# Second phase: turned, normalised rows go SBUF to SBUF instead of through a DRAM scratch tensor

A Trainium2 kernel in raw Bass, reviewed for correctness before it was run.

## The reference

~~~python
import numpy as np
import jax
import jax.numpy as jnp
def _softmax(x, axis=-1):
    return jax.nn.softmax(x, axis=axis)
def _gelu(x):
    return jax.nn.gelu(x, approximate=True)
def _silu(x):
    return jax.nn.silu(x)
def _sigmoid(x):
    return jax.nn.sigmoid(x)
def _layernorm(x, axis=-1, eps=1e-05):
    m = jnp.mean(x, axis=axis, keepdims=True)
    v = jnp.var(x, axis=axis, keepdims=True)
    return (x - m) / jnp.sqrt(v + eps)
def _scatter_add(tgt, idx, src, axis=0):
    return tgt.at[idx].add(src)
def _segment_sum(src, seg, n):
    return jax.ops.segment_sum(src, seg, n)
kernel_name = 'mk_seq_preln_d1_jaxref_r2_2a0788'
def setup_inputs(seed: int=0):
    np.random.seed(seed)
    _w = jnp.asarray
    def _L0_attn_setup():
        import jax, jax.numpy as jnp
        import numpy as np
        B, N, D = (2, 4096, 512)
        H, Dh = (16, 64)
        P = H * Dh
        EPS = 1e-06
        DECAY_BIAS_SHIFT = 2.0
        def _elu_plus_one(x):
            return jax.nn.elu(x) + 1.0
        def _ssd_scan(q, k, v, a, eps):
            qT = jnp.moveaxis(q, 2, 0)
            kT = jnp.moveaxis(k, 2, 0)
            vT = jnp.moveaxis(v, 2, 0)
            aT = jnp.moveaxis(a, 2, 0)
            Bb, Hh, _, Dk = q.shape
            Dv = v.shape[-1]
            S0 = jnp.zeros((Bb, Hh, Dk, Dv), q.dtype)
            z0 = jnp.zeros((Bb, Hh, Dk), q.dtype)
            def step(carry, inp):
                S, z = carry
                qt, kt, vt, at = inp
                S = at[..., None, None] * S + kt[..., :, None] * vt[..., None, :]
                z = at[..., None] * z + kt
                num = jnp.einsum('bhk,bhkv->bhv', qt, S)
                den = jnp.einsum('bhk,bhk->bh', qt, z) + eps
                return ((S, z), num / den[..., None])
            _, outT = jax.lax.scan(step, (S0, z0), (qT, kT, vT, aT))
            return jnp.moveaxis(outT, 0, 2)
        key = jax.random.key(seed)
        ks = jax.random.split(key, 7)
        s_in = 1.0 / np.sqrt(D)
        s_out = 1.0 / np.sqrt(P)
        return {'x': jax.random.normal(ks[0], (B, N, D), jnp.float32), 'Wq': jax.random.normal(ks[1], (D, P), jnp.float32) * s_in, 'Wk': jax.random.normal(ks[2], (D, P), jnp.float32) * s_in, 'Wv': jax.random.normal(ks[3], (D, P), jnp.float32) * s_in, 'Wo': jax.random.normal(ks[4], (P, D), jnp.float32) * s_out, 'Wa': jax.random.normal(ks[5], (D, H), jnp.float32) * s_in, 'ba': jnp.zeros((H,), jnp.float32)}
    _L0_attn_in = _L0_attn_setup()
    def _L0_ffn_setup():
        import jax, jax.numpy as jnp
        import numpy as np
        B, S, K, N = (8, 4096, 512, 512)
        key = jax.random.key(seed)
        k1, k2, k3, k4 = jax.random.split(key, 4)
        x = jax.random.normal(k1, (B, S, K), dtype=jnp.float32)
        CB = jnp.clip(jnp.round(jax.random.normal(k2, (N, K), dtype=jnp.float32) * 42.0), -127.0, 127.0)
        SCB = jax.random.uniform(k3, (N,), dtype=jnp.float32, minval=0.5, maxval=2.0)
        bias = jax.random.normal(k4, (N,), dtype=jnp.float32) * 0.02
        return {'x': x, 'CB': CB, 'SCB': SCB, 'bias': bias}
    _L0_ffn_in = _L0_ffn_setup()
    _d = {'L0_attn_x': _L0_attn_in['x'], 'L0_attn_Wq': _L0_attn_in['Wq'], 'L0_attn_Wk': _L0_attn_in['Wk'], 'L0_attn_Wv': _L0_attn_in['Wv'], 'L0_attn_Wo': _L0_attn_in['Wo'], 'L0_attn_Wa': _L0_attn_in['Wa'], 'L0_attn_ba': _L0_attn_in['ba'], 'L0_ffn_CB': _L0_ffn_in['CB'], 'L0_ffn_SCB': _L0_ffn_in['SCB'], 'L0_ffn_bias': _L0_ffn_in['bias']}
    _x0 = _d['L0_attn_x']
    _d['L0_attn_x'] = jax.random.normal(jax.random.fold_in(jax.random.key(seed), 1), (4, 2048, 512), dtype=_x0.dtype)
    del _x0
    return _d
def reference(L0_attn_x, L0_attn_Wq, L0_attn_Wk, L0_attn_Wv, L0_attn_Wo, L0_attn_Wa, L0_attn_ba, L0_ffn_CB, L0_ffn_SCB, L0_ffn_bias):
    def _L0_attn_ref(x, Wq, Wk, Wv, Wo, Wa, ba):
        import jax, jax.numpy as jnp
        import numpy as np
        B, N, D = (2, 4096, 512)
        H, Dh = (16, 64)
        P = H * Dh
        EPS = 1e-06
        DECAY_BIAS_SHIFT = 2.0
        def _elu_plus_one(x):
            return jax.nn.elu(x) + 1.0
        def _ssd_scan(q, k, v, a, eps):
            qT = jnp.moveaxis(q, 2, 0)
            kT = jnp.moveaxis(k, 2, 0)
            vT = jnp.moveaxis(v, 2, 0)
            aT = jnp.moveaxis(a, 2, 0)
            Bb, Hh, _, Dk = q.shape
            Dv = v.shape[-1]
            S0 = jnp.zeros((Bb, Hh, Dk, Dv), q.dtype)
            z0 = jnp.zeros((Bb, Hh, Dk), q.dtype)
            def step(carry, inp):
                S, z = carry
                qt, kt, vt, at = inp
                S = at[..., None, None] * S + kt[..., :, None] * vt[..., None, :]
                z = at[..., None] * z + kt
                num = jnp.einsum('bhk,bhkv->bhv', qt, S)
                den = jnp.einsum('bhk,bhk->bh', qt, z) + eps
                return ((S, z), num / den[..., None])
            _, outT = jax.lax.scan(step, (S0, z0), (qT, kT, vT, aT))
            return jnp.moveaxis(outT, 0, 2)
        b, n, _ = x.shape
        q = (x @ Wq).reshape(b, n, H, Dh).transpose(0, 2, 1, 3)
        k = (x @ Wk).reshape(b, n, H, Dh).transpose(0, 2, 1, 3)
        v = (x @ Wv).reshape(b, n, H, Dh).transpose(0, 2, 1, 3)
        q = _elu_plus_one(q)
        k = _elu_plus_one(k)
        a = jax.nn.sigmoid(x @ Wa + ba + DECAY_BIAS_SHIFT)
        a = a.transpose(0, 2, 1)
        out = _ssd_scan(q, k, v, a, EPS)
        out = out.transpose(0, 2, 1, 3).reshape(b, n, P)
        return out @ Wo
    def _L0_ffn_ref(x, CB, SCB, bias):
        import jax, jax.numpy as jnp
        import numpy as np
        B, S, K, N = (8, 4096, 512, 512)
        out = jnp.einsum('bsk,nk->bsn', x, CB)
        out = out * (SCB * (1.0 / 127.0)) + bias
        return out
    x = L0_attn_x
    x = x + _L0_attn_ref(_layernorm(x, axis=-1), L0_attn_Wq, L0_attn_Wk, L0_attn_Wv, L0_attn_Wo, L0_attn_Wa, L0_attn_ba)
    x = x + _L0_ffn_ref(_layernorm(x, axis=-1), L0_ffn_CB, L0_ffn_SCB, L0_ffn_bias)
    return x
_drawn_inputs = setup_inputs
def setup_inputs(seed=0):
    import zlib
    import numpy as np
    out = dict(_drawn_inputs(seed))
    spreads = {'L0_attn_ba': (0.0, 0.522)}
    factors = {'L0_attn_Wq': 3.791, 'L0_ffn_bias': 30.734}
    for name, (base, spread) in spreads.items():
        noise = np.random.default_rng([zlib.crc32(name.encode()), seed]).standard_normal(out[name].shape)
        drawn = base * np.exp(spread * noise) if base else spread * noise
        out[name] = jnp.asarray(drawn.astype(out[name].dtype))
    for name, factor in factors.items():
        out[name] = (out[name] * factor).astype(out[name].dtype)
    return out
~~~

## The kernel before

This version passed the check below.

Parts that the change does not touch are left out, as marked.

~~~python
import concourse.bass as bass
from concourse import mybir
from contextlib import ExitStack
def gated_linear_attention_block(
    nc: bass.Bass,
    x: bass.AP,
    xT: bass.AP,
    Wq: bass.AP,
    Wk: bass.AP,
    Wv: bass.AP,
    Wo: bass.AP,
    Wa: bass.AP,
    ba: bass.AP,
    CBT: bass.AP,
    SCB: bass.AP,
    bias: bass.AP,
    out: bass.AP,
):
    fp32 = mybir.dt.float32
    fp32r = mybir.dt.float32r
    ALU = mybir.AluOpType
    ACT = mybir.ActivationFunctionType
    B, N, DM = x.shape
    P = Wq.shape[1]
    H = Wa.shape[1]
    DH = P // H
    E = DH + 1
    C = 128
    L = C // 2
    NC = B * N // C
    CB_ = N // C
    KT = DM // 128
    PT = P // 128
    U = 512
    NP = P // U
    NU = 3 * NP
    QT = U // (2 * C)
    NQ = PT // QT
    HU = U // DH
    GH = 4
    HH = 2 * GH
    GR = 32
    LN_EPS = 1e-5
    DEN_EPS = 1e-6
    SHIFT = 2.0
    FIRST, LAST = 4, NC - 4
    PE_FIRST, PE_LAST = 2, NC - 2
    x_rows = x.rearrange("b n d -> (b n) d")
    out_rows = out.rearrange("b n d -> (b n) d")
    xT_rows = xT.rearrange("q d c -> (q d) c")
    SQ = 32
    x1_cols = nc.dram_tensor("x1_cols", [NC, C * DM], fp32).ap()
    attn_cols = nc.dram_tensor("attn_cols", [NC, C * P], fp32).ap()
    decay_rows = nc.dram_tensor("decay_rows", [NC // 2, 4 * GR * L], fp32).ap()
    product_rows = nc.dram_tensor("product_rows", [NC, H * C], fp32).ap()
    norm_rows = nc.dram_tensor("norm_rows", [C, 4], fp32).ap()
    def slab(u):
        w = (Wq, Wk, Wv)[u * U // P]
        c = u * U % P
        return w[:, c:c + U].rearrange("(k p) n -> p k n", p=128)
    def row(eng, n):
        if isinstance(n, int):
            return n * C
        at = eng.snap(n * C)
        eng.compute_val(at)
        return at
    def exists(n):
        return not isinstance(n, int) or 0 <= n < NC
    def wait(eng, sem, value):
        if value is not None:
            eng.wait_ge(sem, value)
    def counts(eng, i, per, offsets):
        found = {}
        for d in offsets:
            if isinstance(i, int):
                found[d] = per * (i + d + 1) if i + d >= 0 else None
            else:
                found[d] = eng.snap(per * (i + d + 1))
                eng.compute_val(found[d])
        return found
    def steps(eng, step, first, last, looped=(FIRST, LAST)):
        for i in range(first, looped[0]):
            step(i, i // 2, i % 2)
        with eng.Fori(looped[0] // 2, looped[1] // 2) as r:
            for b in range(2):
                step(2 * r + b, r, b)
        for i in range(looped[1], last):
            step(i, i // 2, i % 2)
    with ExitStack() as ctx:
        def sb(name, shape, dt=fp32):
            return ctx.enter_context(nc.sbuf_tensor(name, shape, dt))
        def pb(name, banks=1):
            return ctx.enter_context(nc.psum_tensor(name, [128, 512 * banks], fp32))
        def sem(name):
            return ctx.enter_context(nc.semaphore(name))
        w_hi = sb("w_hi", [128, NU, KT, U], fp32r)
        w_lo = sb("w_lo", [128, NU, KT, U], fp32r)
        xT_hi = sb("xT_hi", [128, KT, 2 * C], fp32r)
        xT_lo = sb("xT_lo", [128, KT, 2 * C], fp32r)
        bias_b = sb("bias_b", [128, DM])
        at_rows = [sb(f"at_rows{b}", [128, P]) for b in range(2)]
        x_in = [sb(f"x_in{b}", [128, DM]) for b in range(2)]
        wa_raw = sb("wa_raw", [128, KT, H])
        wa = sb("wa", [128, KT, GR])
        xt = [sb(f"xt{b}", [128, DM]) for b in range(2)]
        xT_in = sb("xT_in", [128, KT, 2 * C])
        norm_b = bias_b[:, :].rearrange("p (c s a) -> p a s c", s=2, a=2)
# ... lines 108 to 133 left out
        D = sb("D", [128, H, L])
        M = sb("M", [128, 2, HH, L])
        S = [sb(f"S{b}", [128, PT, E]) for b in range(2)]
# ... lines 137 to 157 left out
        fT_hi, fT_lo = ([w[:, 3, 2 + b, :].rearrange("p (j c) -> p j c", c=C) for b in range(2)] for w in (w_hi, w_lo))
        fT_in = [t.rearrange("p (j c) -> p j c", c=C) for t in pieces(kT, 2)]
        x1t = pieces(D, 2)
        x1 = [t[:, :] for t in relu_t]
        x1b = [t[:, :] for t in exp_t]
# ... lines 163 to 172 left out
        G = [pb(f"G{b}") for b in range(2)]
        SC = pb("SC", 2)
        NUM = pb("NUM", 2)
        DS = pb("DS", 2)
        W = GH * E
        ZC = 512 - L
        TF = SC[:, :].rearrange("p (a x) -> p a x", a=2)[:, :, 0:KT * L]
        Y = [DS[:, 512:1024], DS[:, 0:512]]
        F = [NUM[:, 512:1024], NUM[:, 0:512]]
# ... lines 182 to 226 left out
        exp_q_ready = [sem(f"exp_q_ready{u}") for u in range(NQ)]
        k_ready = [sem(f"k_ready{j}") for j in range(NP)]
        q_ready = [sem(f"q_ready{u}") for u in range(NQ)]
        kT_ready = sem("kT_ready")
        kT_copied = [sem(f"kT_copied{a}") for a in range(2)]
        v_ready = [sem(f"v_ready{j}") for j in range(NP)]
        z_ready = sem("z_ready")
        logits_ready = sem("logits_ready")
        exp_z_ready = sem("exp_z_ready")
        one_exp_ready = sem("one_exp_ready")
        a_ready = sem("a_ready")
        pT_ready = sem("pT_ready")
        decay_ready = sem("decay_ready")
        decay_stored = sem("decay_stored")
        abc_loaded = [sem(f"abc_loaded{r}") for r in range(2)]
        pbc_loaded = [sem(f"pbc_loaded{r}") for r in range(2)]
        pc_ready = sem("pc_ready")
        D_ready = [sem(f"D_ready{r}") for r in range(2)]
        vw_ready = [sem(f"vw_ready{r}") for r in range(2)]
        qs_ready = [sem(f"qs_ready{r}") for r in range(2)]
        scores_ready = sem("scores_ready")
        M_ready = [sem(f"M_ready{r}") for r in range(2)]
        inter_ready = [sem(f"inter_ready{r}") for r in range(2)]
        num_ready = [sem(f"num_ready{r}") for r in range(2)]
        num_copied = [sem(f"num_copied{r}") for r in range(2)]
        delta_ready = [sem(f"delta_ready{r}") for r in range(2)]
        mid_ready = [sem(f"mid_ready{r}") for r in range(2)]
        carry_ready = [sem(f"carry_ready{r}") for r in range(2)]
        mid_scaled = [sem(f"mid_scaled{r}") for r in range(2)]
        state_ready = [sem(f"state_ready{r}") for r in range(2)]
        den_ready = [sem(f"den_ready{r}") for r in range(2)]
        rden_ready = [sem(f"rden_ready{r}") for r in range(2)]
        num_normal = [sem(f"num_normal{r}") for r in range(2)]
        attn_ready = [sem(f"attn_ready{r}") for r in range(2)]
        oT_hi_ready = [sem(f"oT_hi_ready{h}") for h in range(2)]
        oT_lo_ready = [sem(f"oT_lo_ready{h}") for h in range(2)]
        Y_ready = sem("Y_ready")
        x1_ready = sem("x1_ready")
        stats2_ready = sem("stats2_ready")
        moments2_ready = sem("moments2_ready")
        vareps2_ready = sem("vareps2_ready")
        rstd2_ready = sem("rstd2_ready")
        x1n_ready = sem("x1n_ready")
        x1b_ready = sem("x1b_ready")
        x1t_ready = sem("x1t_ready")
        x1t_stored = sem("x1t_stored")
        fT_loaded = sem("fT_loaded")
        fT_ready = sem("fT_ready")
        fT_hi_ready = sem("fT_hi_ready")
        fT_lo_ready = sem("fT_lo_ready")
        F_ready = sem("F_ready")
        y_ready = sem("y_ready")
        y_stored = sem("y_stored")
        block = ctx.enter_context(nc.Block())
        def xT_bank(s):
            return (SC, DS)[s][:, 0:512]
        def tokens(s):
            return slice(C * s, C * s + C)
        def tiles_of(bank):
            return bank.rearrange("p (k c) -> p k c", c=C)
        def stretch(a):
            return slice(L * a, L * a + L)
        def turned_in(b, r):
            return at_cols[b][:, r, :, :, :].rearrange("p a j t -> p j a t")
        def turned_out(t, r):
            return t[:, GH * r:GH * r + GH, :].rearrange("p j (a t) -> p j a t", a=2)
        def both_of(banks):
            return banks.rearrange("p a (j t) -> p a j t", t=L)
        def by_stretch(t):
            return t.rearrange("p j (a t) -> p a j t", a=2)
        def twos(r):
            return slice(GH * r, GH * (r + 1))
        def hs(r):
            return slice(HH * r, HH * (r + 1))
        def cols_of(n):
            return attn_cols[bass.ds(n, 1), :].rearrange("o (c r f b t) -> (o c) r f b t", c=2, r=2, f=SQ, t=L)
        def load_attn(eng, n, b):
            for a in range(2):
                for e in range(2):
                    eng.dma_start(at_cols[b][64 * e:64 * e + 64, :, a, :, :].rearrange("p r j t -> p r (j t)"),
                                  cols_of(n)[a ^ e, :, :, :, :]
                                  .rearrange("r f (h a j) t -> a (f h) r (j t)", h=2, a=2)[a]).then_inc(rows_loaded, 16)
        @block.sync
        def _(sp):
            for s in range(2):
                sp.dma_start(xt[s][:, :], x_rows[C * s:C * s + C, :]).then_inc(x_loaded[s], 16)
            for n, u in enumerate(order):
                for kt in range(KT):
                    sp.dma_start(raw[KT * n + kt], slab(u)[:, kt, :]).then_inc(raw_loaded[n], 16)
                if n == 0:
                    sp.dma_start(wa_raw[:, :, :], Wa.rearrange("(k p) h -> p k h", p=128)).then_inc(small_loaded, 16)
# ... lines 318 to 330 left out
            def ffn_weights():
                for r in range(2):
                    sp.wait_ge(D_ready[r], NC)
                sp.wait_ge(qs_ready[0], NC)
                sp.wait_ge(scores_ready, NC)
                sp.dma_start(scale, SCB.rearrange("(a n) -> a n", a=1).broadcast_to([128, DM]))\
                    .then_inc(scale_loaded, 16)
                for kt in range(KT):
                    sp.dma_start(raw_wf[kt], CBT[128 * kt:128 * kt + 128, :]).then_inc(wf_loaded, 16)
                sp.wait_ge(xT_normal, NC // 2 - 1)
                sp.dma_start(bias_b[:, :], bias.rearrange("(a n) -> a n", a=1).broadcast_to([128, DM]))\
                    .then_inc(bias_loaded, 16)
            def store_rows(r, n, count):
                here = chunk_at(n)
                sp.wait_ge(attn_ready[r], count)
                for c in range(2):
                    for half in range(2):
                        q = 64 * c + SQ * half
                        sp.dma_start(cols_of(here)[c, r, :, :, SQ * half:SQ * half + SQ],
                                     attn[q:q + SQ, U * r:U * r + U].rearrange("f (b t) -> f b t", t=SQ))\
                            .then_inc(attn_stored[r], 16)
            def load_x(n, b):
                sp.dma_start(x_in[b][:, :], x_rows[bass.ds(row(sp, n), C), :]).then_inc(xin_loaded, 16)
            def load(n, b):
                load_attn(sp, n, b)
                load_x(n, b)
            def chunk_at(n):
                if isinstance(n, int):
                    return n
# ... lines 360 to 362 left out
            def step(i, pair, b):
# ... lines 364 to 366 left out
                p80 = counts(sp, pair, 80, (1,))
                this_pair, next_pair = chunk_at(pair), chunk_at(pair + 1)
                this, coming = chunk_at(i), chunk_at(i + 1)
                def spread_decays(r, of_pair, c):
                    wait(sp, D_ready[r], one[0 - r])
                    for a in range(2):
                        at = GR * L * (2 * a + c) + HH * L * r
                        sp.dma_start(abc[64 * a:64 * a + 64, HH * L * r:HH * L * (r + 1)],
                                     decay_rows[bass.ds(of_pair, 1), at:at + HH * L].broadcast_to([64, HH * L]))\
                            .then_inc(abc_loaded[r], 16)
                def products(r, n):
                    wait(sp, qs_ready[r], one[0 - r])
                    wait(sp, pc_ready, one[0])
                    for e in range(2):
                        sp.dma_start(pbc[64 * e:64 * e + 64, twos(r), :],
                                     product_rows[bass.ds(n, 1), HH * C * r:HH * C * (r + 1)]
                                     .rearrange("a (t e c) -> e a t c", e=2, c=C)[e]
                                     .broadcast_to([64, GH, C])).then_inc(pbc_loaded[r], 16)
                def store_decays():
                    sp.wait_ge(decay_ready, pairs[1])
                    sp.dma_start(decay_rows[bass.ds(next_pair, 1), :].rearrange("o (g t) -> (o g) t", t=L),
                                 aT[:, :]).then_inc(decay_stored, 16)
                    for c in range(2):
                        n = chunk_at(i + 1 + c)
                        for a in range(2):
                            g = GR * (2 * a + c)
                            sp.dma_start(product_rows[bass.ds(n, 1), :].rearrange("o (h c) -> (o h) c", h=H)[:, L * a:L * a + L],
                                         pT[g:g + H, :]).then_inc(decay_stored, 16)
                    sp.wait_ge(decay_stored, p80[1])
                def load_rows():
                    for s in range(2):
                        later = row(sp, i + 3 + s)
                        sp.wait_ge(stats_ready, pairs[1])
                        sp.dma_start(xt[s][:, :], x_rows[bass.ds(later, C), :]).then_inc(x_loaded[s], 16)
                def load_columns():
                    sp.wait_ge(xT_lo_ready[1], pairs[1])
                    sp.wait_ge(z_ready, pairs[1])
                    at = (pair + 2) * DM
                    if not isinstance(pair, int):
                        at = sp.snap(at)
                        sp.compute_val(at)
                    sp.dma_start(xT_in[:, :, :], xT_rows[bass.ds(at, DM), :].rearrange("(k p) c -> p k c", p=128))\
                        .then_inc(xT_loaded, 16)
                def store_norm():
# ... lines 411 to 426 left out
                if b == 0 and exists(i + 1):
                    spread_decays(0, this_pair, 1)
                if b == 1 and exists(i + 3) and exists(i):
                    load_rows()
                if isinstance(i, int) and i == NC - 3:
                    output_weights(1)
                if isinstance(i, int) and i == NC:
                    sp.wait_ge(rows_loaded, 128)
                    for h in range(2):
                        sp.wait_ge(oT_lo_ready[h], 1)
                    load_attn(sp, 2, 0)
                    ffn_weights()
                if exists(i - 2):
                    store_rows(1, i - 2, one[-2])
                if b == 1 and exists(i):
                    products(1, this)
                if gates:
                    store_decays()
                    if not exists(i):
                        sp.wait_ge(w_lo_ready, KT)
                    spread_decays(0, next_pair, 0)
                    products(0, coming)
                    if exists(i + 3):
                        load_columns()
                if b == 0 and exists(i):
                    products(1, this)
                if b == 0 and exists(i + 1):
                    products(0, coming)
                if isinstance(i, int) and i == NC - 1:
                    sp.wait_ge(wo_lo_ready, KT + 2)
                    sp.wait_ge(rows_loaded, 64)
                    sp.wait_ge(xin_loaded, 16)
                    load(1, 1)
                if exists(i - 1):
                    store_rows(0, i - 1, one[-1])
                if isinstance(i, int) and i == NC - 4:
                    output_weights(0)
                if isinstance(i, int) and i == NC - 2:
                    for r in range(2):
                        sp.wait_ge(attn_stored[r], 64)
                    sp.wait_ge(wo_lo_ready, KT)
                    load(0, 0)
            steps(sp, step, -1, NC + 2)
            def step2(i, _, b):
                one = counts(sp, i, 1, (-3, -2, -1, 0))
                x16 = counts(sp, i, 16, (-3, 0))
                r64 = counts(sp, i, 64, (-2,))
                y16 = counts(sp, i, 16, (-4,))
                turning = exists(i - 2) and exists(i)
                if turning:
                    sp.wait_ge(x1t_ready, one[-2])
                    for g in range(4):
                        q = SQ * g
                        sp.dma_start(x1_cols[bass.ds(chunk_at(i - 1), 1), :]
                                     .rearrange("o (f b t) -> (o f) b t", f=SQ, t=C)[:, :, q:q + SQ],
                                     x1t[1 - b][q:q + SQ, :].rearrange("f (b t) -> f b t", t=SQ)).then_inc(x1t_stored, 16)
                if turning:
                    sp.wait_ge(x1t_stored, r64[-2])
                    if isinstance(i, int) and i == 2:
                        sp.wait_ge(scores_ready, NC + 1)
                    if exists(i - 3):
                        wait(sp, fT_loaded, x16[-3])
                        wait(sp, fT_lo_ready, one[-3])
                    sp.dma_start(fT_in[1 - b].rearrange("p j c -> p (j c)"),
                                 x1_cols[bass.ds(chunk_at(i - 1), 1), :].rearrange("o (p c) -> (o p) c", p=128))\
                        .then_inc(fT_loaded, 16)
                if exists(i + 1):
                    sp.wait_ge(xin_loaded, x16[0])
                    sp.wait_ge(x1_ready, one[-1])
                    load_x(chunk_at(i + 1), 1 - b)
                if exists(i - 3):
                    wait(sp, y_stored, y16[-4])
                    wait(sp, y_ready, one[-3])
                    sp.dma_start(out_rows[bass.ds(row(sp, i - 3), C), :], y[1 - b]).then_inc(y_stored, 16)
            steps(sp, step2, 1, NC + 3)
            sp.wait_ge(y_stored, 16 * NC)
        @block.gpsimd
        def _(pool):
            pool.memset(ident[:, :], 0.0).then_inc(blank, 1)
            pool.memset(eye8[:, :, :], 0.0).then_inc(blank, 1)
            pool.memset(keep[:, :], 1.0).then_inc(blank, 1)
            pool.memset(minus_half[:, :], -0.5)
            pool.memset(zeros[:, :], 0.0)
            pool.memset(minus_ba[:, :], -SHIFT)
            pool.memset(wa[:, :, H:GR], 0.0)
            for b in range(2):
                pool.memset(S[b][:, :, :], 0.0)
            pool.memset(S_part[:, :, :], 0.0)
            for b in range(2):
                pool.memset(v1[b][:, :, DH:E], 1.0)
            pool.wait_ge(blank, 3)
            pool.memset(keep[0:GR, 0:NC // 2:CB_ // 2], 0.0)
            pool.affine_select(out=ident[:, :], in_=ident[:, :], compare_op=ALU.not_equal, fill=1.0,
                               base=0, pattern=[[-1, 128]], channel_multiplier=1)
            pool.affine_select(out=eye8[:, :, :], in_=eye8[:, :, :], compare_op=ALU.not_equal, fill=1.0,
                               base=0, pattern=[[0, HH], [-1, L]], channel_multiplier=1).then_inc(blank, 1)
            pool.wait_ge(blank, 4)
            pool.affine_select(out=eye8[:, :, :], in_=eye8[:, :, :], compare_op=ALU.not_equal, fill=1.0,
                               base=-L, pattern=[[0, HH], [-1, L]], channel_multiplier=1).then_inc(consts_ready, 1)
            def inverse_deviation(count):
                pool.wait_ge(vareps_ready, count)
                pool.tensor_tensor(moments[:, :, 1], vareps[:, :], minus_half[:, :], ALU.pow).then_inc(rstd_ready, 1)
            def inverse_deviation2(count):
                pool.wait_ge(vareps2_ready, count)
                pool.tensor_tensor(rstd2[:, :], vareps2[:, :], minus_half[:, 0:1], ALU.pow).then_inc(rstd2_ready, 1)
            def step(i, pair, b):
                if b == 0 and exists(i + 2):
                    pairs = counts(pool, pair, 1, (0, 1))
                    p16 = counts(pool, pair, 16, (0,))
                    inverse_deviation(pairs[1])
                    x4 = xT_in[:, :, :].rearrange("p k (s c) -> p k s c", s=2)
# ... lines 538 to 560 left out
        def _(act):
# ... lines 562 to 669 left out
                if gates and not first:
                    exp_logits()
                if second:
                    act.wait_ge(v_unit_ready[0], 1)
                    act.activation(v1[0][:, hs(0), 0:DH], G1[:, :].rearrange("p (h d) -> p h d", h=HU), ACT.Copy)\
                        .then_inc(v_ready[0], 1)
                    split_hi(4)
                    split_hi(5)
                closing = isinstance(i, int) and i == NC - 2
                if closing:
                    output_weights_hi(0, range(KT))
                if exists(i):
                    k1_parts()
                    copy_v(1)
                if second:
                    chunk_decay(-1, None, 32, None)
                if gates:
                    if not first:
                        x_hi(1)
                    k0_parts()
                    if first:
                        split_hi(2)
                        exp_logits()
                    q_parts(0)
                    q_parts(1)
                    if first:
                        split_hi(3)
                    else:
                        chunk_decay(i, one, c32[1], c32[0])
                        copy_v(0)
                elif b == 1 and exists(i):
                    chunk_decay(i, one, None, c32[0])
                elif exists(i):
                    q_parts(2)
                    q_parts(3)
                    if closing:
                        output_weights_hi(1, range(KT, KT + 2))
                    k0_parts()
                    chunk_decay(i, one, c32[1], c32[0])
                    if closing:
                        output_weights_hi(1, range(KT + 2, PT))
                    copy_v(0)
            steps(act, step, -1, NC + 2)
            def step2(i, _, b):
                one = counts(act, i, 1, (-4, -1, 0))
                x16 = counts(act, i, 16, (-3,))
                r64 = counts(act, i, 64, (1,))
                def turned_hi(count, of):
                    act.wait_ge(fT_ready, count)
                    act.activation(by_stretch(fT_hi[of]), both_of(TF), ACT.Copy).then_inc(fT_hi_ready, 1)
                if exists(i + 1):
                    rows_hi(r64[1], one[-1], 1 - b)
                if isinstance(i, int) and i == 2:
                    turned_hi(1, 0)
                elif exists(i - 2):
                    act.wait_ge(fT_loaded, x16[-3])
                    if exists(i - 4):
                        wait(act, F_ready, one[-4])
                    act.activation(fT_hi[b], fT_in[b], ACT.Copy).then_inc(fT_hi_ready, 1)
                if exists(i + 2):
                    ahead = i + 2
                    if not isinstance(i, int):
                        ahead = act.snap(ahead)
                        act.compute_val(ahead)
                    if isinstance(i, int) and i == NC - 4:
                        for r in range(2):
                            act.wait_ge(attn_stored[r], 64 * NC)
                    for r in range(2):
                        act.wait_ge(oT_lo_ready[r], one[0])
                    load_attn(act, ahead, b)
                if isinstance(i, int) and i == 1:
                    ffn_weights_hi()
                if isinstance(i, int) and i == NC:
                    act.wait_ge(F_ready, NC - 2)
                    turned_hi(2, 1 - b)
            steps(act, step2, 1, NC + 1)
        @block.vector
        def _(dve):
            def x_stats(count16):
                for s in range(2):
                    dve.wait_ge(x_loaded[s], count16)
                    made = nc.vector.bn_stats(stats[:, s, :], xt[s][:, :])
                made.then_inc(stats_ready, 1)
            def x_moments(count):
                for s in range(2):
                    made = nc.vector.bn_aggr(moments[:, s, :], stats[:, s, :])
                made.then_inc(moments_ready, 1)
                dve.wait_ge(moments_ready, count)
                nc.vector.tensor_scalar(vareps[:, :], moments[:, :, 1], LN_EPS, None, ALU.add)\
                    .then_inc(vareps_ready, 1)
            def first_x_normal():
                dve.wait_ge(rstd_ready, 1)
                for s in range(2):
                    nc.vector.tensor_scalar(xt[s][:, :], xt[s][:, :], moments[:, s, 0:1], moments[:, s, 1:2],
                                            ALU.subtract, ALU.mult).then_inc(xn_ready, 1)
            def x_lo(s, count, whole):
                dve.wait_ge(xT_hi_ready[s], count)
                nc.vector.tensor_tensor(xT_lo[:, :, tokens(s)], whole, xT_hi[:, :, tokens(s)].bitcast(fp32),
                                        ALU.subtract).then_inc(xT_lo_ready[s], 1)
            def split_lo(n):
                for kt in range(KT):
# ... lines 771 to 828 left out
            def step(i, pair, b):
                one = counts(dve, i, 1, (-3, -2, -1, 0, 1))
                pairs = counts(dve, pair, 1, (-1, 0, 1, 2))
                x16 = counts(dve, pair, 16, (-1, 0, 1, 2))
                c32 = counts(dve, i, 32, (-1, 0, 1))
                a64 = counts(dve, i, 64, (-3, -2))
# ... lines 835 to 841 left out
                def elu_q(u, buffer):
                    dve.wait_ge(exp_q_ready[u], pairs[1] if b == 1 else pairs[0])
                    wait(dve, scores_ready, one[0])
                    wait(dve, qs_ready[u // 2], one[0] if b == 1 else one[-1])
                    nc.vector.scalar_tensor_tensor(qT[:, QT * u:QT * u + QT, :].rearrange("p k c -> p (k c)"),
# ... lines 847 to 881 left out
                def masked(r):
                    dve.wait_ge(scores_ready, one[0])
                    dve.wait_ge(D_ready[r], one[0 - r])
                    wait(dve, num_ready[r], one[-1 - r])
# ... lines 886 to 894 left out
                def normalised(r):
# ... lines 896 to 906 left out
                    dve.wait_ge(num_normal[r], one[-1 - r])
                    nc.vector.transpose(attn[:, U * r:U * r + U].rearrange("p (h b t) -> p h b t", h=2, t=SQ),
                                        num_sb[r][:, :, :, 0:DH].rearrange("p a j (f h) -> p h (a j) f", h=2))\
                        .then_inc(attn_ready[r], 1)
# ... lines 911 to 914 left out
                def decays():
# ... lines 916 to 920 left out
                    dve.wait_ge(a_ready, pairs[1])
                    nc.vector.tensor_tensor_scan(pT[:, :], aT[:, :], zeros[:, :], keep[:, bass.ds(pair + 1, 1)],
                                                 ALU.mult, ALU.add).then_inc(pT_ready, 1)
                    dve.wait_ge(pT_ready, pairs[1])
# ... lines 925 to 981 left out
                if gates:
# ... lines 983 to 987 left out
                    if normal:
                        x_stats(x16[2])
                        dve.wait_ge(stats_ready, pairs[2])
                        dve.wait_ge(norm_stored, x16[0])
                    elu_q(0, 0)
                    if normal:
                        x_moments(pairs[2])
                    elu_q(1, 1)
                    if first:
                        split_lo(3)
                        x_stats(x16[2])
                        dve.wait_ge(stats_ready, pairs[2])
                        x_moments(pairs[2])
                        split_lo(4)
                    decay_matrix(0)
                elif exists(i + 1):
                    elu_q(2, 1)
                    decay_matrix(0)
                    elu_q(3, 0)
                    if isinstance(i, int) and i == NC - 2:
                        output_weights_lo(range(KT, KT + 2))
                    elu_k(0, 1)
                for r in (1, 0):
                    if exists(i - r) and exists(i + 1 - r):
                        carried_on(r)
                if isinstance(i, int) and i == NC + 1:
                    residual(1, 16, 0)
                    residual_deviation(1)
                    dve.wait_ge(scale_loaded, 16)
                    nc.vector.tensor_scalar(scale, scale, 1.0 / 127.0, None, ALU.mult).then_inc(scaled, 1)
                    normalised(1)
            steps(dve, step, -1, NC + 2)
            def step2(i, _, b):
                one = counts(dve, i, 1, (-3, -2, -1, 0, 1))
                x16 = counts(dve, i, 16, (0,))
                y16 = counts(dve, i, 16, (-4,))
                r64 = counts(dve, i, 64, (-4,))
                def turned_lo(count, of):
                    dve.wait_ge(fT_hi_ready, count)
                    nc.vector.tensor_tensor(by_stretch(fT_lo[of]), both_of(TF), by_stretch(fT_hi[of]).bitcast(fp32),
                                            ALU.subtract).then_inc(fT_lo_ready, 1)
                if exists(i - 1):
                    residual_normal(one[-1], 1 - b)
                if isinstance(i, int) and i == 2:
                    turned_lo(1, 0)
                if exists(i - 2) and exists(i):
                    dve.wait_ge(x1n_ready, one[-1])
                    if exists(i - 4):
                        wait(dve, x1t_stored, r64[-4])
                    nc.vector.transpose(x1t[1 - b].rearrange("p (x b t) -> p x b t", x=4, t=SQ),
                                        x1n[1 - b].rearrange("p (b f x) -> p x b f", f=SQ, x=4)).then_inc(x1t_ready, 1)
                if exists(i + 1):
                    rows_lo(one[1], 1 - b)
                if exists(i - 3) and exists(i - 1):
                    dve.wait_ge(fT_hi_ready, one[-2])
                    nc.vector.tensor_tensor(fT_lo[b], fT_in[b], fT_hi[b].bitcast(fp32), ALU.subtract)\
                        .then_inc(fT_lo_ready, 1)
                if isinstance(i, int) and i == NC:
                    turned_lo(NC, 1 - b)
                if exists(i - 3):
                    dve.wait_ge(F_ready, one[-3])
                    dve.wait_ge(x1b_ready, one[-3])
                    if exists(i - 4):
                        wait(dve, y_stored, y16[-4])
                    nc.vector.tensor_tensor(y[1 - b], F[1 - b], x1b[1 - b], ALU.add).then_inc(y_ready, 1)
                if isinstance(i, int) and i == NC:
                    dve.wait_ge(y_ready, NC - 2)
                    with_bias(1 - b)
                if exists(i):
                    residual(one[0], x16[0], b)
                    if isinstance(i, int) and i == 1:
                        dve.wait_ge(bias_loaded, 16)
                    residual_deviation(one[0], 1 - b)
                if isinstance(i, int) and i == 1:
                    ffn_weights_lo()
            steps(dve, step2, 1, NC + 3)
        @block.tensor
        def _(pe):
            def transpose_x(s):
                pe.wait_ge(xn_ready, s + 1)
                for kt in range(KT):
                    made = nc.tensor.transpose(xT_bank(s)[:, C * kt:C * kt + C],
                                               xt[s][:, 128 * kt:128 * kt + 128], ident[:, :])
                made.then_inc(xnT_ready[s], 1)
            def warming(times):
                for _ in range(times):
                    nc.tensor.matmul(G[0][:, 0:128], ident[:, :], ident[:, :], start=True, stop=True)
            def halves_turned(to, j, rows):
                turned = []
                for a in range(2):
                    ps = slice(64 * a, 64 * a + 64)
                    turned.append(nc.tensor.transpose(to[a][:, L * j:L * j + L], rows[ps, 128 * j:128 * j + 128],
                                                      ident[ps, ps]))
                return turned
# ... lines 1082 to 1103 left out
            def step(i, pair, b):
# ... lines 1105 to 1208 left out
                def scores():
# ... lines 1210 to 1215 left out
                    for r in (1, 0):
                        if exists(i - r):
                            for j in range(GH):
                                for e in range(2):
                                    for a in range(2):
# ... lines 1221 to 1223 left out
                                        made = nc.tensor.matmul(SC[64 * a:64 * a + 64, at:at + L],
                                                                kT[ps, GH * r + j, ts],
                                                                qT[ps, GH * r + j, C * (b ^ r) + L * a:C * (b ^ r) + L * a + L],
                                                                start=True, stop=True)
                    made.then_inc(scores_ready, 1)
                def gate_logits():
                    if exists(i):
# ... lines 1231 to 1320 left out
            def step2(i, _, b):
                one = counts(pe, i, 1, (-4, -2, 0))
                def ffn_product(count, of):
                    pe.wait_ge(fT_lo_ready, count)
                    passes(F[of], (fT_hi[of], fT_lo[of]), (wf_hi, wf_lo), range(KT), KT).then_inc(F_ready, 1)
                def turn(count, of):
# ... lines 1327 to 1339 left out
                if isinstance(i, int) and i == NC:
                    pe.wait_ge(fT_lo_ready, 1)
                    turn(NC, 1 - b)
                if isinstance(i, int) and i == 2:
# ... lines 1344 to 1354 left out
def kernel(L0_attn_x, L0_attn_Wq, L0_attn_Wk, L0_attn_Wv, L0_attn_Wo, L0_attn_Wa, L0_attn_ba,
# ... lines 1356 to 1364 left out
    for name, a in ins.items():
        a = np.ascontiguousarray(a)
        arrays[f"in_{name}"] = a
        args[name] = nc.dram_tensor(f"in_{name}", a.shape, mybir.dt.from_np(a.dtype), kind="ExternalInput").ap()
    shape = arrays["in_x"].shape
    args["out"] = nc.dram_tensor("out_rows", shape, mybir.dt.float32, kind="ExternalOutput").ap()
# ... lines 1371 to 1374 left out
~~~

## The change

The second LayerNorm's output must reach the FFN matmul with features on partitions. Previously the block-transposed tile `x1t` was stored to `x1_cols` in DRAM and then loaded into `fT_in`. The new version writes the four 32-token slices of `fT_in` straight from `x1t` with four SBUF-to-SBUF DMAs, which saves one DMA round trip per chunk. The semaphore `x1t_stored` disappears, and `fT_loaded` now counts 64 per chunk, both for readers of `fT_in` and for the reuse of `x1t`.

~~~diff
--- before.py
+++ after.py
@@ -48,9 +48,8 @@
     x_rows = x.rearrange("b n d -> (b n) d")
     out_rows = out.rearrange("b n d -> (b n) d")
     xT_rows = xT.rearrange("q d c -> (q d) c")
     SQ = 32
-    x1_cols = nc.dram_tensor("x1_cols", [NC, C * DM], fp32).ap()
     attn_cols = nc.dram_tensor("attn_cols", [NC, C * P], fp32).ap()
     decay_rows = nc.dram_tensor("decay_rows", [NC // 2, 4 * GR * L], fp32).ap()
     product_rows = nc.dram_tensor("product_rows", [NC, H * C], fp32).ap()
     norm_rows = nc.dram_tensor("norm_rows", [C, 4], fp32).ap()
@@ -268,9 +267,8 @@
         rstd2_ready = sem("rstd2_ready")
         x1n_ready = sem("x1n_ready")
         x1b_ready = sem("x1b_ready")
         x1t_ready = sem("x1t_ready")
-        x1t_stored = sem("x1t_stored")
         fT_loaded = sem("fT_loaded")
         fT_ready = sem("fT_ready")
         fT_hi_ready = sem("fT_hi_ready")
         fT_lo_ready = sem("fT_lo_ready")
@@ -468,29 +466,21 @@
                     load(0, 0)
             steps(sp, step, -1, NC + 2)
             def step2(i, _, b):
                 one = counts(sp, i, 1, (-3, -2, -1, 0))
-                x16 = counts(sp, i, 16, (-3, 0))
-                r64 = counts(sp, i, 64, (-2,))
+                x16 = counts(sp, i, 16, (0,))
                 y16 = counts(sp, i, 16, (-4,))
                 turning = exists(i - 2) and exists(i)
                 if turning:
+                    if isinstance(i, int) and i == 2:
+                        sp.wait_ge(scores_ready, NC + 1)
+                    if exists(i - 3):
+                        wait(sp, fT_lo_ready, one[-3])
                     sp.wait_ge(x1t_ready, one[-2])
                     for g in range(4):
                         q = SQ * g
-                        sp.dma_start(x1_cols[bass.ds(chunk_at(i - 1), 1), :]
-                                     .rearrange("o (f b t) -> (o f) b t", f=SQ, t=C)[:, :, q:q + SQ],
-                                     x1t[1 - b][q:q + SQ, :].rearrange("f (b t) -> f b t", t=SQ)).then_inc(x1t_stored, 16)
-                if turning:
-                    sp.wait_ge(x1t_stored, r64[-2])
-                    if isinstance(i, int) and i == 2:
-                        sp.wait_ge(scores_ready, NC + 1)
-                    if exists(i - 3):
-                        wait(sp, fT_loaded, x16[-3])
-                        wait(sp, fT_lo_ready, one[-3])
-                    sp.dma_start(fT_in[1 - b].rearrange("p j c -> p (j c)"),
-                                 x1_cols[bass.ds(chunk_at(i - 1), 1), :].rearrange("o (p c) -> (o p) c", p=128))\
-                        .then_inc(fT_loaded, 16)
+                        sp.dma_start(fT_in[1 - b][:, :, q:q + SQ],
+                                     x1t[1 - b][q:q + SQ, :].rearrange("f (b t) -> f b t", t=SQ)).then_inc(fT_loaded, 16)
                 if exists(i + 1):
                     sp.wait_ge(xin_loaded, x16[0])
                     sp.wait_ge(x1_ready, one[-1])
                     load_x(chunk_at(i + 1), 1 - b)
@@ -711,19 +701,18 @@
                     copy_v(0)
             steps(act, step, -1, NC + 2)
             def step2(i, _, b):
                 one = counts(act, i, 1, (-4, -1, 0))
-                x16 = counts(act, i, 16, (-3,))
-                r64 = counts(act, i, 64, (1,))
+                r64 = counts(act, i, 64, (-3, 1))
                 def turned_hi(count, of):
                     act.wait_ge(fT_ready, count)
                     act.activation(by_stretch(fT_hi[of]), both_of(TF), ACT.Copy).then_inc(fT_hi_ready, 1)
                 if exists(i + 1):
                     rows_hi(r64[1], one[-1], 1 - b)
                 if isinstance(i, int) and i == 2:
                     turned_hi(1, 0)
                 elif exists(i - 2):
-                    act.wait_ge(fT_loaded, x16[-3])
+                    act.wait_ge(fT_loaded, r64[-3])
                     if exists(i - 4):
                         wait(act, F_ready, one[-4])
                     act.activation(fT_hi[b], fT_in[b], ACT.Copy).then_inc(fT_hi_ready, 1)
                 if exists(i + 2):
@@ -1032,9 +1021,9 @@
                     turned_lo(1, 0)
                 if exists(i - 2) and exists(i):
                     dve.wait_ge(x1n_ready, one[-1])
                     if exists(i - 4):
-                        wait(dve, x1t_stored, r64[-4])
+                        wait(dve, fT_loaded, r64[-4])
                     nc.vector.transpose(x1t[1 - b].rearrange("p (x b t) -> p x b t", x=4, t=SQ),
                                         x1n[1 - b].rearrange("p (b f x) -> p x b f", f=SQ, x=4)).then_inc(x1t_ready, 1)
                 if exists(i + 1):
                     rows_lo(one[1], 1 - b)
~~~

## The check

The check is the build for the chip, then a run in the instruction-level simulator with its race detector on. The run must end, and the outputs must be finite and agree with the reference within bounds. The ways it can end:

A. it passes
B. a data race: two accesses to the same memory (SBUF, PSUM or DRAM) that nothing orders, a PSUM bank conflict among them
C. a semaphore race: a wait that different increments can meet, or an increment or clear that is not ordered with a wait and can change what the wait sees
D. deadlock or hang: instructions wait on each other for ever, whether the build finds the cycle, the simulator stops, or the run times out
E. NaN or inf turns up in an output or on the way
F. wrong values: finite, but they differ from the reference by more than the check allows
G. a read of memory that was never written or still holds another tile's data, or an access out of bounds
H. the build refuses the kernel: no space, an operand or instruction that the hardware rules do not allow, or a check of the builder such as low-precision accumulation
I. the chip stops the program with an error

## The review, before the run

With these inputs NC = 64. SP turns chunk i-1 at trips i = 2..63, which is 62 chunks. Chunks 0 and 63 take the PE path.

**Layout.** The transpose gives `x1t[32g+f, 128x+32b+t]` = token 32g+t, feature 128b+4f+x. The source is walked as (f, 4x+b, t) over [32, 16, 32]. The destination `fT_in[1 - b][:, :, q:q+SQ]` is walked as (p, j, t) over [128, 4, 32]. With p = 4f+x and j = b, both orders agree element for element. The result is feature 128j+p at token q+t, as before. The four slices cover all 128 tokens, so nothing is left unwritten.

**Shapes at the build.** The two sides have equal sizes but different shapes, and every other DMA shown has matching ones. Neither side steps partitions in a later dim, so the addressing is legal. Only a strict shape check in the builder would refuse it.

**Final counts.** ACT at trip i reads chunk i-2 and waits for `r64[-3]` = 64(i-2), the total after SP's trip i-1. At i = 64 that is 64·62, which matches. DVE waits for `r64[-4]` = 64(i-3) before it overwrites chunk i-3's `x1t`, which also matches.

**Reuse of `fT_in`.** SP waits for `fT_lo_ready` ≥ i-2, so chunk i-3's `fT_lo` is done. That op follows `fT_hi`, so both readers are finished. The first write over `kT` still follows `scores_ready` ≥ NC+1.

**Deadlock.** Apart from `scores_ready` at trip 2, which TensorE raises in its first phase, the reordered waits in SP depend only on DVE and ACT trip i-1 and on DVE's transpose at trip i. Those on DVE and ACT need SP's trip i-2, so there is no cycle.

**Rounds of `fT_loaded` in flight (least trusted).** The old SP code had `wait(sp, fT_loaded, x16[-3])` before the next load, so one load at a time could increment the semaphore. That wait is gone. What remains before chunk i-1's four DMAs is `fT_lo_ready` ≥ i-2 and `x1t_ready` ≥ i-1. Neither proves that chunk i-2's four DMAs have landed:
- `fT_lo_ready` ≥ i-2 reaches back only to chunk i-3.
- DVE transposes chunk i-1 before it computes `fT_lo` for chunk i-2 in the same trip. Before the transpose it has waited only for `fT_loaded` ≥ 64(i-3).
- DVE's earlier `fT_hi_ready` wait, from trip i-1, covers chunk i-3. The residual and its statistics for chunk i-1 have no visible dependence on chunk i-2's load.

Concretely, SP at trip 2 issues chunk 1's DMAs into `fT_in[1]`. At trip 3 it waits for `fT_lo_ready` ≥ 1 (chunk 0, turned by PE) and `x1t_ready` ≥ 2. DVE's transpose of chunk 2 has no `fT_loaded` wait, because `exists(i - 4)` is false. SP then issues chunk 2's DMAs, also onto `fT_loaded`.

ACT's trip 3 waits for `fT_loaded` ≥ 64. That can be met by 48 from chunk 1 and 16 from chunk 2, or by partial increments of several DMAs. ACT would then copy `fT_in[1]` before one slice has landed.

The Trainium skill's DMA page describes this case: DMAs complete out of order even on one queue, and two in flight on one semaphore let a wait pass early. Two buffers do not help, since both share one semaphore. The pattern recurs on later trips. DVE's wait for 64(i-3) has the same weakness once two rounds overlap.

In simulated time chunk 1 probably lands well before chunk 2 is issued, so the values would likely be right. A detector that reasons about order would still object. The natural report is about the semaphore, with a data race on `fT_in` as its consequence.

**Numerics.** They are unchanged.

Chances: A 13%, B 7%, C 62%, D 2%, E 1%, F 2%, G 1%, H 11%, I 1%.

Forecast: C

## The result

The version failed with a semaphore race.

~~~text
SemaphoreRace: SP (I-661) increments semaphore 231:fT_loaded from 64 to 80 and is not ordered after Activation (I-1426)'s wait for it >= 64, which can be met by SP (I-652) (incremented it to 16), SP (I-653) (incremented it to 32), SP (I-654) (incremented it to 48), SP (I-655) (incremented it to 64) and also by SP (I-653) (incremented it to 32), SP (I-654) (incremented it to 48), SP (I-655) (incremented it to 64) and this update: on hardware the wait may pass after either.
~~~

## The repair

A later version passed the same check. Against the failing version:

~~~diff
--- before.py
+++ after.py
@@ -462,24 +462,26 @@
                 if isinstance(i, int) and i == NC - 2:
                     for r in range(2):
                         sp.wait_ge(attn_stored[r], 64)
                     sp.wait_ge(wo_lo_ready, KT)
                     load(0, 0)
             steps(sp, step, -1, NC + 2)
             def step2(i, _, b):
                 one = counts(sp, i, 1, (-3, -2, -1, 0))
                 x16 = counts(sp, i, 16, (0,))
+                r64 = counts(sp, i, 64, (-3,))
                 y16 = counts(sp, i, 16, (-4,))
                 turning = exists(i - 2) and exists(i)
                 if turning:
                     if isinstance(i, int) and i == 2:
                         sp.wait_ge(scores_ready, NC + 1)
                     if exists(i - 3):
+                        wait(sp, fT_loaded, r64[-3])
                         wait(sp, fT_lo_ready, one[-3])
                     sp.wait_ge(x1t_ready, one[-2])
                     for g in range(4):
                         q = SQ * g
                         sp.dma_start(fT_in[1 - b][:, :, q:q + SQ],
                                      x1t[1 - b][q:q + SQ, :].rearrange("f (b t) -> f b t", t=SQ)).then_inc(fT_loaded, 16)
                 if exists(i + 1):
                     sp.wait_ge(xin_loaded, x16[0])
                     sp.wait_ge(x1_ready, one[-1])
~~~

## Which parts matter

Each of these was run through the same check:

- only the part of the repair at lines 471 to 471 (from `y16 = counts(sp, i, 16, (-4,))`) of the failing version: failed with a semaphore race, as before

## Why

**Lines that cause it.** After the change, each turning trip of SP's `step2` issues four DMAs that each do `.then_inc(fT_loaded, 16)`. Both halves of `fT_in` share this one semaphore. The change also removed two waits that had kept rounds apart, each on its own semaphore: `sp.wait_ge(x1t_stored, r64[-2])` and `wait(sp, fT_loaded, x16[-3])`. The second made SP see the previous load of `fT_in` complete before issuing the next. What is left in the turning block before a round, from trip 3 on, is `wait(sp, fT_lo_ready, one[-3])` and `sp.wait_ge(x1t_ready, one[-2])`.

**Counting out the message.** `turning` is first true at i = 2, so trip 2 issues the first four increments, to 16, 32, 48 and 64. The message gives these as I-652 to I-655. The fifth increment, from 64 to 80, is the g = 0 DMA of trip 3, so that is I-661. On ACT, trip 2 takes `turned_hi(1, 0)`. Trip 3 is the first to run `act.wait_ge(fT_loaded, r64[-3])`, with 64 · (3 - 3 + 1) = 64. That is the wait in I-1426.

**Why I-661 can meet it.** SP at trip 3 waits for `fT_lo_ready` ≥ 1, which concerns chunk 0, a chunk that never uses `fT_loaded`. It also waits for `x1t_ready` ≥ 2, the second transpose on DVE. At trip 3 DVE issues that transpose before its own `dve.wait_ge(fT_hi_ready, one[-2])`, and `exists(i - 4)` is false, so the transpose waits on no `fT_loaded` value. Nothing makes SP's second round follow the landing of the first.

The value 64 can therefore be 16 · 4 from the first round. It can also be 16 · 3 from I-653, I-654 and I-655 plus 16 from I-661, with I-652 still in flight. These are the two sets the message lists. In the second case ACT can copy `fT_in[1]` before the slice of I-652 has landed.

**The repair.** `wait(sp, fT_loaded, r64[-3])` is the line that cures it. At trip i it waits for 64 · (i - 2), and trips 2 to i - 1 have issued exactly i - 2 rounds of 64. SP issues nothing more on the semaphore until every earlier increment has arrived, so the new wait can be met in only one way.

ACT's wait for 64 · (i - 2) can then be met only by completed rounds, because the next round does not exist before the count stands there. DVE's `wait(dve, fT_loaded, r64[-4])` becomes unambiguous for the same reason. This is real ordering on the issuing engine. It restores, in units of 64, the old wait in units of 16.

`r64 = counts(sp, i, 64, (-3,))` only supplies the value. Run alone, it failed with the same kind of race. The wait without that line was not run; as printed it would lack its operand. The diff holds nothing else.

**Not settled.** The runs do not show whether a data race on `fT_in` or `x1t` would have been reported next, or whether any value in the simulator was wrong. A semaphore per buffer half, with SP keeping its `fT_lo_ready` wait, might also separate the rounds; not run. No timing of the repaired kernel is shown.

## On a chip

It could do harm on a chip: ACT may copy a stale slice of `fT_in`, which can give wrong output with no error. This rests on the Trainium skill's DMA page, which says that DMAs sharing a semaphore in flight can let a wait pass early and reports stale data observed that way on trn2. Whether the first round is ever late enough here is shown by nothing, since this kernel was not run on a chip.

## The review in hindsight

The review was right. The deciding step was to ask what the remaining waits prove once `wait(sp, fT_loaded, x16[-3])` is gone: "Neither proves that chunk i-2's four DMAs have landed". It closed an indirect route, through DVE, by reading code order within the trip: "DVE transposes chunk i-1 before it computes `fT_lo` for chunk i-2".

It then worked trips 2 and 3 with numbers, and its split, "48 from chunk 1 and 16 from chunk 2", is the second set in the tool's message. It also separated final counts, which it found correct, from the ways an intermediate count can be reached. That is why matching totals did not lead it to a pass. Its expectation that the values would likely be right in simulated time is neither confirmed nor refuted by the run. No real flaw shows.

## What to carry to other kernels

When a change removes a memory hop, list every wait that goes with it and ask what each also ordered; a wait that looks like plain data arrival may be what kept two rounds of DMAs off one semaphore. Matching totals are not enough: for each wait, check whether increments of a later round can be issued before the earlier round has fully arrived. Double buffering does not by itself keep the rounds apart while both halves count on one semaphore. A wait by the issuing engine for the full earlier count, placed before the next round, cured it here.
